# A change to a kernel

A Trainium2 kernel in raw Bass. Each change is traced through the code before it is run; then its result is given, and at the end why.

## The inputs

The reference program's inputs, by name, type and shape:

~~~text
x: float32 [4, 512, 512]
itok_BxS_13_99985: int32 [4, 512]
ctx_2048: float32 [4, 512, 512]
g_xattn: float32 [1]
g_ffn: float32 [1]
L0_ffn_gate_weight: float32 [64, 512]
L0_ffn_Wg: float32 [64, 352, 512]
L0_ffn_Wu: float32 [64, 352, 512]
L0_ffn_Wd: float32 [64, 512, 352]
L0_ffn_Sg: float32 [704, 512]
L0_ffn_Su: float32 [704, 512]
L0_ffn_Sd: float32 [512, 704]
~~~

## The kernel

This version passes the check below. Parts that the changes do not touch are left out, as marked.

~~~python
from contextlib import ExitStack
import concourse.bass as bass
from concourse import mybir
P = 128
ALU = mybir.AluOpType
ACT = mybir.ActivationFunctionType
F32 = mybir.dt.float32
F32R = mybir.dt.float32r
BF16 = mybir.dt.bfloat16
I32 = mybir.dt.int32
U32 = mybir.dt.uint32
X = mybir.AxisListType.X
T, H = 2048, 512
KH = H // P
NTOK = T // P
XE, XF = 4, 512
PER_EXPERT = 25000 // XE
NT = NTOK + XE - 1
E, M = 64, 352
MT = [P, P, M - 2 * P]
CAP = 192
HC = CAP // 2
TOPK, NG, TOPG = 6, 8, 3
GS = E // NG
MS = 704
MST = [P] * 4 + [96] * 2
MSO = [P * min(i, 4) + 96 * max(i - 4, 0) for i in range(6)]
EPS = 1e-5
RW = H + E + 1
FLOOR = -87.3365
BIG = 1e30
SKIP = 2 * T
NOSLOT = 32768
GROUP = 2
NGRP = NTOK // GROUP
GN = GROUP * P
WGU, WD = KH * 2 * M, 3 * H
WE = WGU + WD
SGU, SD = KH * 2 * MS, 6 * H
WX = XE * KH * XF
def at_least(engine, sem, value):
    if not isinstance(value, int) or value > 0:
        engine.wait_ge(sem, value)
def build(nc, x, tid, ctxT, g_x, g_f, gateT, wgu, wdA, wdB, sgu, sdA, sdB, out):
    x1_rows = nc.dram_tensor("x1_rows", [T, 2 * H], F32).ap()
    slots = nc.dram_tensor("slots", [E * CAP, RW], F32).ap()
    last_rows = nc.dram_tensor("last_rows", [E, H], F32).ap()
    ctx = ExitStack()
    with ctx:
        def sem(name):
            return ctx.enter_context(nc.semaphore(name))
        base = (nc.sbuf_base + 63) // 64 * 64
        top = [base]
        def sb(name, shape, dt, at=None):
            size = 1
            for d in shape[1:]:
                size *= d
            size *= 2 if dt == BF16 else 4
            size = (size + 31) // 32 * 32
            offset = top[0] if at is None else at
            t = nc.alloc_sbuf_tensor_at(name, shape, dt, offset=offset)
            if at is None:
                top[0] += size
            return t, offset, offset + size
        def keep(name, shape, dt):
            return sb(name, shape, dt)[0]
        ident = keep("ident", [P, P], F32)
        before = keep("before", [P, P], BF16)
# ... lines 69 to 88 left out
        def region(start):
            at = [start]
            def alloc(name, shape, dt):
                t, _, end = sb(name, shape, dt, at=at[0])
                at[0] = end
                return t
            return alloc
# ... lines 96 to 102 left out
        st6 = a("st6", [P, 2, 6], F32)
# ... lines 104 to 107 left out
        mvA = a("mvA", [P, 2, 2], F32)
# ... lines 109 to 150 left out
        b_ = region(xs_at + 4 * NTOK * RW)
# ... lines 152 to 159 left out
        EW = E + 2
        r_at = [raw_at]
        def ra(name, shape, dt, at=None):
            t, off, end = sb(name, shape, dt, at=r_at[0] if at is None else at)
            if at is None:
                r_at[0] = end
            return t, off
# ... lines 167 to 170 left out
        z4, z4_at = ra("z4", [P, NTOK, EW], F32)
        z5, z5_at = ra("z5", [P, NTOK, EW], F32)
        z7, z7_at = ra("z7", [P, NTOK, EW], F32)
        mask, _ = ra("mask", [P, NTOK, E], BF16)
        pre, _ = ra("pre", [P, NTOK + 1, E], BF16)
        g13r, _ = ra("g13r", [P, NTOK, NG + 5], F32)
        assert r_at[0] <= raw_end
        c_ = region(xs_at)
        xg = c_("xg", [HC, 2, 2, RW], F32)
        xT = c_("xT", [P, 2, 2, KH, CAP], F32R)
        c_ = region(hTg_at)
        actC = c_("actC", [P, 2, 2, 3, CAP], F32R)
        suC = c_("suC", [P, 3, CAP], F32)
        acC = c_("acC", [P, 3, CAP], F32)
        ot = c_("ot", [HC, 2, 2, H], F32)
        wcol = c_("wcol", [HC, 2, 2], F32)
        tokc = c_("tokc", [HC, 2, 2], U32)
        lastS = c_("lastS", [E, H], F32)
        fb = sb("fb", [P, NTOK, H], F32, at=xs_at)[0]
        print("SBUF", top[0], scratch)
        PS = ctx.enter_context(nc.psum_tensor("PS", [P, 8, H], F32))
        s_tid, s_gates, s_gatew = sem("tid_loaded"), sem("gates_loaded"), sem("gatew_loaded")
        s_wx = [sem(f"wx_loaded{e}") for e in range(XE)]
# ... lines 194 to 209 left out
        s_bn1, s_ag1, s_bn2, s_ag2 = sem("stats1"), sem("aggregate1"), sem("stats2"), sem("aggregate2")
# ... lines 211 to 221 left out
        s_tg2, s_ghi, s_glo = sem("h_group_turned"), sem("hTg_hi"), sem("hTg_lo")
        s_gu, s_suB, s_acB = sem("gateup_done"), sem("siluB_ready"), sem("actB_product")
        s_bhi, s_blo, s_dn = sem("actB_hi"), sem("actB_lo"), sem("downB_done")
        s_res = sem("shared_added")
        s_st = [sem(f"out_stored{i}") for i in range(2)]
        s_raw = [sem(f"expert_weights_loaded{i}") for i in range(2)]
        s_xg = [sem(f"expert_rows_loaded{i}") for i in range(2)]
        s_whi, s_wlo = sem("w_hi"), sem("w_lo")
        s_tx, s_xhi, s_xlo = sem("x_turned"), sem("xT_hi"), sem("xT_lo")
        s_cgu, s_csu, s_cac = sem("expert_gateup_done"), sem("expert_silu"), sem("expert_product")
        s_ahi, s_alo, s_cd = sem("expert_act_hi"), sem("expert_act_lo"), sem("expert_down_done")
        s_ot, s_wc = sem("expert_out_ready"), sem("slot_weights_ready")
        s_add = sem("rows_added")
        s_last = [sem(f"last_row_stored{i}") for i in range(2)]
        s_ll, s_f, s_fe, s_fa = sem("last_rows_loaded"), sem("over_done"), sem("over_copied"), sem("over_added")
        SH_CHUNKS = [(k * 2 * MS, 2 * MS, P) for k in range(KH)] + \
                    [(SGU + i * H, H, MST[i]) for i in range(6)]
        W_CHUNKS = [(k * 2 * M, 2 * M, P) for k in range(KH)] + \
                   [(WGU + i * H, H, MT[i]) for i in range(3)]
        x1_tiled = x1_rows.rearrange("(i p) h -> p i h", p=P)
        out_tiled = out.rearrange("(i p) h -> p i h", p=P)
        def w_part(par, part, lo, n, rows_=P):
            o = par * 2 * WE + (part * WGU + lo if lo < WGU else 2 * WGU + part * WD + lo - WGU)
            return parts[0:rows_, o:o + n]
        def sh_part(part, lo, n, rows_=P):
            o = part * (SGU + SD) + lo
            return parts[0:rows_, o:o + n]
        def wait_apart(engine, sem_, value):
            at_least(engine, sem_, value)
            if not isinstance(value, int):
                engine.sem_inc(s_apart, 1)
        CBANK = (6, 7, 2)
        block = ctx.enter_context(nc.Block())
        @block.sync
        def _(sp):
            sp.dma_start(tidi[:, :], tid).then_inc(s_tid, 16)
            for e in range(XE):
                sp.dma_start(raw[:, e * KH * XF:(e + 1) * KH * XF], ctxT[e]).then_inc(s_wx[e], 16)
            sp.dma_start(gates[:, 0:1], g_x.broadcast_to([P, 1])).then_inc(s_gates, 16)
            sp.dma_start(gates[:, 1:2], g_f.broadcast_to([P, 1])).then_inc(s_gates, 16)
            sp.dma_start(gate_w[:, :, :], gateT).then_inc(s_gatew, 16)
# ... lines 263 to 277 left out
            def b2_load(g, gp):
                if not (isinstance(g, int) and g < 2):
                    wait_apart(sp, s_st[gp], (g - gp) * 8)
                src = x1_rows[bass.ds(g * GN, GN), :].rearrange("(q p) h -> p q h", p=P)
                sp.dma_start(xrow[:, gp, :, :], src).then_inc(s_xr[gp], 16)
            def b2_store(g, gp):
                wait_apart(sp, s_res, GROUP * (g + 1))
                dst = out[bass.ds(g * GN, GN), :].rearrange("(q p) h -> p q h", p=P)
                sp.dma_start(dst, xrow[:, gp, :, 0:H]).then_inc(s_st[gp], 16)
# ... lines 287 to 292 left out
            def load_w(e, par):
                wait_apart(sp, s_wlo, 7 * (e - 1) if not isinstance(e, int) or e > 1 else 0)
                o = par * WE
                sp.dma_start(raw[:, o:o + WGU], wgu[bass.ds(e, 1)].rearrange("o p n -> (o p) n")).then_inc(s_raw[par], 16)
                sp.dma_start(raw[:, o + WGU:o + WGU + 2 * H], wdA[bass.ds(e, 1)].rearrange("o p n -> (o p) n")).then_inc(s_raw[par], 16)
                sp.dma_start(raw[0:MT[2], o + WGU + 2 * H:o + WE], wdB[bass.ds(e, 1)].rearrange("o p n -> (o p) n")).then_inc(s_raw[par], 16)
            def load_x(e, par):
                if not isinstance(e, int) or e > 1:
                    wait_apart(sp, s_tx, e - 1)
                    wait_apart(sp, s_wc, 2 * (e - 1))
                src = slots[bass.ds(e * CAP, CAP), :].rearrange("(c p) w -> p c w", p=HC)
                sp.dma_start(xg[:, par, :, :], src).then_inc(s_xg[par], 16)
# ... lines 305 to 320 left out
        def _(pool):
# ... lines 322 to 347 left out
            pool.wait_ge(s_list, 1)
            def rstdA(j):
                pool.wait_ge(s_var, j + 1)
                if j >= 2:
                    pool.wait_ge(s_hn, j - 1)
                pool.tensor_tensor(rsA[:, j % 2:j % 2 + 1], veA[:, j % 2:j % 2 + 1],
                                   minus_half[:, 0:1], ALU.pow).then_inc(s_rstd, 1)
            def gather(j):
                if j >= 2:
                    pool.wait_ge(s_x[j % 2], 16 * (j // 2))
                pool.indirect_dma_start(xs[:, j, :], None, x,
                                        bass.IndirectOffsetOnAxis(ap=list_g[:, j:j + 1], axis=0),
                                        bounds_check=T - 1, oob_is_err=False).then_inc(s_x[j % 2], 16)
            def rstd2(j):
                pool.wait_ge(s_var2, j + 1)
                if j >= 2:
                    pool.wait_ge(s_h2, j - 1)
                pool.tensor_tensor(rs2[:, j % 2:j % 2 + 1], ve2[:, j % 2:j % 2 + 1],
                                   minus_half[:, 0:1], ALU.pow).then_inc(s_rstd2, 1)
            def scatter(j):
                pool.wait_ge(s_h2, j + 1)
                pool.indirect_dma_start(x1_rows, bass.IndirectOffsetOnAxis(ap=list_s[:, j:j + 1], axis=0),
                                        yrow[:, j % 2, :], None, bounds_check=T - 1,
                                        oob_is_err=False).then_inc(s_x1s[j % 2], 16)
            AHEAD = 4
            for j in range(AHEAD):
                gather(j)
            rstdA(0)
            rstdA(1)
            for j in range(NT):
                if j + AHEAD < NT:
                    gather(j + AHEAD)
                if j + 2 < NT:
                    rstdA(j + 2)
                if j >= 1:
                    rstd2(j - 1)
                if j >= 2:
                    scatter(j - 2)
            scatter(NT - 2)
            rstd2(NT - 1)
            scatter(NT - 1)
            pool.wait_ge(s_x1s[0], 16 * ((NT + 1) // 2))
            pool.tensor_copy(rows[:, :, RW - 1:RW], tok_id[:, :].unsqueeze(2)).then_inc(s_row, 1)
# ... lines 391 to 395 left out
            for i in range(NTOK):
                for k in range(TOPK):
                    pool.indirect_dma_start(slots, bass.IndirectOffsetOnAxis(ap=slot_of[:, i, k:k + 1], axis=0),
                                            rows[:, i, :], None, bounds_check=E * CAP - 1,
                                            oob_is_err=False).then_inc(s_disp, 16)
            pool.wait_ge(s_st[0], 16 * NGRP // 2)
            pool.wait_ge(s_st[1], 16 * NGRP // 2)
            def add_rows(e, par):
                pool.wait_ge(s_wc, 2 * (e + 1))
                at_least(pool, s_add, 32 * e)
                for c in range(2):
                    wait_apart(pool, s_ot, 2 * e + c + 1)
                    pool.indirect_dma_start(out, bass.IndirectOffsetOnAxis(ap=tokc[:, par, c:c + 1], axis=0),
                                            ot[:, par, c, :], None, bounds_check=T - 1, oob_is_err=False,
                                            compute_op=ALU.add).then_inc(s_add, 16)
            add_rows(0, 0)
            add_rows(1, 1)
# ... lines 413 to 415 left out
            for r in range(4):
# ... lines 417 to 419 left out
                pool.dma_start(out_tiled[:, 4 * r:4 * r + 4, :], fb[:, 4 * r:4 * r + 4, :],
                               accum_op=ALU.add).then_inc(s_fa, 16)
            pool.wait_ge(s_fa, 64)
        @block.scalar
        def _(act):
# ... lines 425 to 430 left out
            def hi1(j, p):
                act.wait_ge(s_t1, j + 1)
                at_least(act, s_mm1, j - 1 if not isinstance(j, int) or j > 1 else 0)
                nc.scalar.activation(hT[:, p, 0].rearrange("p k n -> p (k n)"), PS[:, 0, :], ACT.Copy).then_inc(s_h1hi, 1)
            def stepA(j, p, more):
                act.wait_ge(s_mm1, j + 1)
                if not isinstance(j, int) or j > 1:
                    act.wait_ge(s_ac, j - 1)
                nc.scalar.activation(suA[:, p, :], PS[:, 2 + p, :], ACT.Silu).then_inc(s_su, 1)
                if more:
                    hi1(j + 1, 1 - p)
                act.wait_ge(s_t2, j + 1)
                if not isinstance(j, int) or j > 1:
                    act.wait_ge(s_mm2, j - 1)
                nc.scalar.activation(aT[:, p, 0].rearrange("p k n -> p (k n)"), PS[:, 1, :], ACT.Copy).then_inc(s_h2hi, 1)
# ... lines 446 to 467 left out
            def hiB(g, gp):
                for q in range(GROUP):
                    act.wait_ge(s_tg2, GROUP * g + q + 1)
                    if not isinstance(g, int) or g > 1:
                        act.wait_ge(s_gu, 6 * (g - 1))
                    elif g == 0:
                        act.wait_ge(s_lg, 4)
                    nc.scalar.activation(hTg[:, gp, 0, :, q * P:(q + 1) * P],
                                         PS[:, q, :].rearrange("p (k n) -> p k n", k=KH), ACT.Copy).then_inc(s_ghi, 1)
            def stepB(g, gp, more):
                for m in range(6):
                    n = 6 * g + m
                    r = MST[m]
                    act.wait_ge(s_gu, n + 1)
                    if not isinstance(g, int) or n > 1:
                        act.wait_ge(s_acB, n - 1)
                    nc.scalar.activation(suB[0:r, m % 2, :], PS[0:r, 2 + m % 2, 0:GN], ACT.Silu).then_inc(s_suB, 1)
                    act.wait_ge(s_acB, n + 1)
                    if not isinstance(g, int) or g > 0:
                        act.wait_ge(s_dn, GROUP * g)
                    nc.scalar.activation(actB[0:r, 0, m, :], acB[0:r, m % 2, :], ACT.Copy).then_inc(s_bhi, 1)
                if more:
                    hiB(g + 1, 1 - gp)
            def over_copy(c):
                act.wait_ge(s_ovT, c + 1)
                nc.scalar.activation(over_wT[:, 4 * c:4 * c + 4, :].rearrange("e i t -> e (i t)"),
                                     PS[0:E, 6 + c % 2, :], ACT.Copy).then_inc(s_ovTc, 1)
            hiB(0, 0)
            act.wait_ge(s_d, 1)
# ... lines 497 to 506 left out
            def hi_w(e, par, k):
                lo, n, r = W_CHUNKS[k]
                nc.scalar.activation(w_part(par, 0, lo, n, r), raw[0:r, par * WE + lo:par * WE + lo + n], ACT.Copy).then_inc(s_whi, 1)
            def wait_w(e, par):
                act.wait_ge(s_raw[par], (e - par) * 24 + 48)
                if not isinstance(e, int) or e > 1:
                    act.wait_ge(s_cd, 2 * (e - 1))
            def hi_x(e, par):
                act.wait_ge(s_tx, e + 1)
                if not isinstance(e, int) or e > 1:
                    act.wait_ge(s_cgu, 3 * (e - 1))
                for b_ in range(2):
                    nc.scalar.activation(xT[:, par, 0, 2 * b_:2 * b_ + 2, :].rearrange("p k n -> p (k n)"),
                                         PS[:, b_, 0:2 * CAP], ACT.Copy).then_inc(s_xhi, 1)
            def stepC(e, par, more):
                if more:
                    wait_w(e + 1, 1 - par)
                    hi_w(e + 1, 1 - par, 0)
                for m in range(3):
                    r = MT[m]
                    act.wait_ge(s_cgu, 3 * e + m + 1)
                    at_least(act, s_cac, 3 * e + m - 2 if not isinstance(e, int) or e > 0 else 0)
                    nc.scalar.activation(suC[0:r, m, :], PS[0:r, CBANK[m], 0:CAP], ACT.Silu).then_inc(s_csu, 1)
                    act.wait_ge(s_cac, 3 * e + m + 1)
                    if not isinstance(e, int) or e > 1:
                        act.wait_ge(s_cd, 2 * (e - 1))
                    nc.scalar.activation(actC[0:r, par, 0, m, :], acC[0:r, m, :], ACT.Copy).then_inc(s_ahi, 1)
                    if more:
                        for k in ((1, 2), (3, 4), (5, 6))[m]:
                            hi_w(e + 1, 1 - par, k)
                if more:
                    hi_x(e + 1, 1 - par)
                act.wait_ge(s_wc, 2 * (e + 1))
                if not isinstance(e, int) or e > 1:
                    act.wait_ge(s_add, 32 * (e - 1))
                    act.wait_ge(s_last[par], (e - par) * 8)
                for c in range(2):
                    act.wait_ge(s_cd, 2 * e + c + 1)
                    nc.scalar.activation(ot[:, par, c, :], PS[0:HC, 4 + c, :], ACT.Copy,
                                         scale=wcol[:, par, c:c + 1]).then_inc(s_ot, 1)
                act.wait_ge(s_ot, 2 * (e + 1))
                act.dma_start(last_rows[bass.ds(e, 1), :], ot[HC - 1:HC, par, 1, :]).then_inc(s_last[par], 16)
# ... lines 549 to 563 left out
            for i in range(NTOK):
                act.wait_ge(s_f, i + 1)
                nc.scalar.activation(fb[:, i, :], PS[:, i % 2, :], ACT.Copy).then_inc(s_fe, 1)
        @block.vector
        def _(dve):
            v = nc.vector
            count = [0]
            def link(ins):
                count[0] += 1
                ins.then_inc(v_a, 1)
                dve.wait_ge(v_a, count[0])
# ... lines 575 to 636 left out
            def bn1(j, p):
                dve.wait_ge(s_x[p], (j - p) * 8 + 16)
                v.bn_stats(st6[:, p, :], xs[:, bass.ds(j, 1), :].rearrange("p o h -> p (o h)")).then_inc(s_bn1, 1)
            def ve1(j, p):
                dve.wait_ge(s_ag1, j + 1)
                if not isinstance(j, int) or j > 1:
                    dve.wait_ge(s_rstd, j - 1)
                v.tensor_scalar(veA[:, p:p + 1], mvA[:, p, 1:2], EPS, None, ALU.add).then_inc(s_var, 1)
            def bn2(j, p):
                dve.wait_ge(s_x1, j + 1)
                v.bn_stats(st2[:, p, :], yrow[:, p, 0:H]).then_inc(s_bn2, 1)
            def var2(j, p):
                dve.wait_ge(s_ag2, j + 1)
                if not isinstance(j, int) or j > 1:
                    dve.wait_ge(s_rstd2, j - 1)
                v.tensor_scalar(ve2[:, p:p + 1], mv2[:, p, 1:2], EPS, None, ALU.add).then_inc(s_var2, 1)
            def norm2(j, p):
                dve.wait_ge(s_rstd2, j + 1)
                v.tensor_scalar(yrow[:, p, H:2 * H], yrow[:, p, 0:H], mv2[:, p, 0:1], rs2[:, p:p + 1],
                                ALU.subtract, ALU.mult).then_inc(s_h2, 1)
            def norm(j, p):
                dve.wait_ge(s_rstd, j + 1)
                if not isinstance(j, int) or j > 1:
                    dve.wait_ge(s_t1, j - 1)
                v.tensor_scalar(hn[:, p, :], xs[:, bass.ds(j, 1), :].rearrange("p o h -> p (o h)"),
                                mvA[:, p, 0:1], rsA[:, p:p + 1], ALU.subtract, ALU.mult).then_inc(s_hn, 1)
            def lo1(j, p):
                dve.wait_ge(s_h1hi, j + 1)
                v.tensor_tensor(hT[:, p, 1].rearrange("p k n -> p (k n)"), PS[:, 0, :],
                                hT[:, p, 0].rearrange("p k n -> p (k n)").bitcast(F32), ALU.subtract).then_inc(s_h1lo, 1)
            def product(j, p):
                dve.wait_ge(s_su, j + 1)
                if not isinstance(j, int) or j > 1:
                    dve.wait_ge(s_t2, j - 1)
                v.tensor_tensor(acA[:, p, :], PS[:, 2 + p, :], suA[:, p, :], ALU.mult).then_inc(s_ac, 1)
            def lo2(j, p):
                dve.wait_ge(s_h2hi, j + 1)
                v.tensor_tensor(aT[:, p, 1].rearrange("p k n -> p (k n)"), PS[:, 1, :],
                                aT[:, p, 0].rearrange("p k n -> p (k n)").bitcast(F32), ALU.subtract).then_inc(s_h2lo, 1)
            def resid(j, p):
                dve.wait_ge(s_mm2, j + 1)
                if not isinstance(j, int) or j > 1:
                    dve.wait_ge(s_x1s[p], (j - p) * 8)
                row = xs[:, bass.ds(j, 1), :].rearrange("p o h -> p (o h)")
                v.scalar_tensor_tensor(yrow[:, p, 0:H], PS[:, 4 + p, :], tg[:, 0:1], row, ALU.mult, ALU.add).then_inc(s_x1, 1)
            for j in range(2):
                bn1(j, j)
                dve.wait_ge(s_bn1, j + 1)
                v.bn_aggr(mvA[:, j, :], st6[:, j, :]).then_inc(s_ag1, 1)
                ve1(j, j)
            norm(0, 0)
            lo1(0, 0)
            def stepA(j, p, more, more2):
                q = 1 - p
                back = not isinstance(j, int) or j > 0
                back2 = not isinstance(j, int) or j > 1
                if more:
                    norm(j + 1, q)
                product(j, p)
                if back2:
                    norm2(j - 2, p)
                if more:
                    lo1(j + 1, q)
                if more2:
                    bn1(j + 2, p)
                if back:
                    resid(j - 1, q)
                    if more2:
                        dve.wait_ge(s_bn1, j + 3)
                    bn2(j - 1, q)
                elif more2:
                    dve.wait_ge(s_bn1, j + 3)
                if more2:
                    v.bn_aggr(mvA[:, p, :], st6[:, p, :]).then_inc(s_ag1, 1)
                    if back:
                        dve.wait_ge(s_bn2, j)
                    ve1(j + 2, p)
                elif back:
                    dve.wait_ge(s_bn2, j)
                if back:
                    v.bn_aggr(mv2[:, q, :], st2[:, q, :]).then_inc(s_ag2, 1)
                lo2(j, p)
                if back:
                    var2(j - 1, q)
            stepA(0, 0, True, True)
            stepA(1, 1, True, True)
            stepA(2, 0, True, True)
            with dve.Fori(0, (NT - 5) // 2) as it:
                stepA(2 * it + 3, 1, True, True)
                stepA(2 * it + 4, 0, True, True)
            stepA(NT - 2, 1, True, False)
            stepA(NT - 1, 0, False, False)
            norm2(NT - 2, 1)
            resid(NT - 1, 0)
            bn2(NT - 1, 0)
            dve.wait_ge(s_bn2, NT)
            v.bn_aggr(mv2[:, 0, :], st2[:, 0, :]).then_inc(s_ag2, 1)
            var2(NT - 1, 0)
            norm2(NT - 1, 0)
            for n_, (lo, n, r) in enumerate(SH_CHUNKS):
                dve.wait_ge(s_shhi, n_ + 1)
                v.tensor_tensor(sh_part(1, lo, n, r), raw[0:r, lo:lo + n],
                                sh_part(0, lo, n, r).bitcast(F32), ALU.subtract).then_inc(s_shlo, 1)
            for c in range(5):
                if c < 4:
# ... lines 742 to 750 left out
            def rlink(ins):
                rcount[0] += 1
                ins.then_inc(v_r, 1)
                dve.wait_ge(v_r, rcount[0])
            def by_tile(t, n=E):
                return t[:, :].unsqueeze(2).broadcast_to([P, NTOK, n])
            def by_expert(t):
                return t[:, :].unsqueeze(1).broadcast_to([P, NTOK, E])
            def each(op, *a_):
                for i in range(NTOK):
                    ins = op(i)
                rlink(ins)
            def r0():
                dve.wait_ge(s_lgc, 4)
                rlink(v.tensor_reduce(mx[:, :], logits[:, :, :], X, ALU.max))
                v.tensor_tensor(z0[:, :, 0:E], logits[:, :, :], by_tile(mx), ALU.subtract).then_inc(s_d, 1)
                dve.wait_ge(s_d, 1)
                v.memset(z4[:, :, E:EW], BIG)
                v.memset(g13[:, :, NG:NG + 5], BIG)
                rlink(v.tensor_scalar(z3[:, :, 0:E], z0[:, :, 0:E], FLOOR, None, ALU.max))
                rlink(v.tensor_reduce(g13[:, :, 0:NG], z3[:, :, 0:E].rearrange("p i (g s) -> p i g s", g=NG), X, ALU.max))
            def r1():
                each(lambda i: v.max(g8[:, i, :], g13[:, i, :]))
                each(lambda i: v.match_replace(g13r[:, i, :], g8[:, i, :], g13[:, i, :], -BIG))
                rlink(v.tensor_scalar(pen[:, :, :], g13r[:, :, 0:NG], -BIG, BIG, ALU.is_equal, ALU.mult))
                rlink(v.tensor_scalar(g8[:, :, :], pen[:, :, :], FLOOR, None, ALU.add))
                rlink(v.tensor_tensor(z4[:, :, 0:E].rearrange("p i (g s) -> p i g s", g=NG),
                                      z3[:, :, 0:E].rearrange("p i (g s) -> p i g s", g=NG),
                                      g8[:, :, :].unsqueeze(3).broadcast_to([P, NTOK, NG, GS]), ALU.min))
            def r2():
                each(lambda i: v.max(key8[:, i, :], z4[:, i, :]))
                each(lambda i: v.match_replace(z5[:, i, :], key8[:, i, :], z4[:, i, :], -BIG))
                v.memset(pre[:, 0, :], 0.0)
                rlink(v.tensor_scalar(mask[:, :, :], z5[:, :, 0:E], -BIG, None, ALU.is_equal))
            def r3():
                for i in range(NTOK):
                    rlink(v.tensor_tensor(pre[:, i + 1, :], pre[:, i, :], mask[:, i, :], ALU.add))
                v.memset(sm[:, :], 0.0).then_inc(s_pre, 1)
            def r4():
                dve.wait_ge(s_exp, 1)
                dve.wait_ge(s_pre, 1)
                rlink(v.tensor_reduce(sm[:, :], z1[:, :, 0:E], X, ALU.add))
                rlink(v.reciprocal(rc[:, :], sm[:, :]))
                rlink(v.tensor_tensor(z2[:, :, 0:E], z1[:, :, 0:E], by_tile(rc), ALU.mult))
                dve.wait_ge(s_cnt, 1)
                v.tensor_scalar(cm1[:, :], PS[:, 6, 0:E], -1.0, None, ALU.add).then_inc(s_cm1, 1)
# ... lines 797 to 812 left out
            def r6():
                rlink(v.tensor_tensor(z4[:, :, 0:E], mask[:, :, :], z0[:, :, 0:E], ALU.subtract))
                v.tensor_tensor(over_w[:, :, :], z4[:, :, 0:E], z2[:, :, 0:E], ALU.mult).then_inc(s_over, 1)
            pieces = [r0, r1, r2, r3, r4, r5, r6]
            def loB(g, gp):
                for q in range(GROUP):
                    dve.wait_ge(s_ghi, GROUP * g + q + 1)
                    v.tensor_tensor(hTg[:, gp, 1, :, q * P:(q + 1) * P], PS[:, q, :].rearrange("p (k n) -> p k n", k=KH),
                                    hTg[:, gp, 0, :, q * P:(q + 1) * P].bitcast(F32), ALU.subtract).then_inc(s_glo, 1)
            def residB(g, gp):
                for q in range(GROUP):
                    dve.wait_ge(s_dn, GROUP * g + q + 1)
                    v.scalar_tensor_tensor(xrow[:, gp, q, 0:H], PS[:, 4 + q, :], tg[:, 1:2], xrow[:, gp, q, 0:H],
                                           ALU.mult, ALU.add).then_inc(s_res, 1)
            def stepB(g, gp, more, routing=()):
                for m in range(6):
                    n, r = 6 * g + m, MST[m]
                    dve.wait_ge(s_suB, n + 1)
                    if not isinstance(g, int) or n > 1:
                        dve.wait_ge(s_bhi, n - 1)
                    v.tensor_tensor(acB[0:r, m % 2, :], PS[0:r, 2 + m % 2, GN:2 * GN], suB[0:r, m % 2, :], ALU.mult).then_inc(s_acB, 1)
                    dve.wait_ge(s_bhi, n + 1)
                    v.tensor_tensor(actB[0:r, 1, m, :], acB[0:r, m % 2, :], actB[0:r, 0, m, :].bitcast(F32),
# ... lines 836 to 849 left out
            stepB(NGRP - 1, 1, False)
            def lo_w(e, par, k):
                lo, n, r = W_CHUNKS[k]
                dve.wait_ge(s_whi, 7 * e + k + 1)
                v.tensor_tensor(w_part(par, 1, lo, n, r), raw[0:r, par * WE + lo:par * WE + lo + n],
                                w_part(par, 0, lo, n, r).bitcast(F32), ALU.subtract).then_inc(s_wlo, 1)
            def lo_x(e, par):
                for b_ in range(2):
                    dve.wait_ge(s_xhi, 2 * e + b_ + 1)
                    v.tensor_tensor(xT[:, par, 1, 2 * b_:2 * b_ + 2, :].rearrange("p k n -> p (k n)"), PS[:, b_, 0:2 * CAP],
                                    xT[:, par, 0, 2 * b_:2 * b_ + 2, :].rearrange("p k n -> p (k n)").bitcast(F32),
                                    ALU.subtract).then_inc(s_xlo, 1)
            def weights_of(e, par):
                dve.wait_ge(s_xg[par], (e - par) * 8 + 16)
                if not isinstance(e, int) or e > 1:
                    dve.wait_ge(s_add, 32 * (e - 1))
                    dve.wait_ge(s_ot, 2 * (e - 1))
                v.tensor_scalar(wcol[:, par, :], xg[:, par, :, bass.ds(e + H, 1)].rearrange("p c o -> p (c o)"),
                                tg[0:HC, 1:2], None, ALU.mult).then_inc(s_wc, 1)
                v.tensor_tensor(tokc[:, par, :], xg[:, par, :, RW - 1], last_skip[:, :], ALU.add).then_inc(s_wc, 1)
            def stepC(e, par, more):
                weights_of(e, par)
                for m in range(3):
                    r = MT[m]
                    dve.wait_ge(s_csu, 3 * e + m + 1)
                    if not isinstance(e, int) or e > 0:
                        dve.wait_ge(s_ahi, 3 * e + m - 2)
                    v.tensor_tensor(acC[0:r, m, :], PS[0:r, CBANK[m], CAP:2 * CAP], suC[0:r, m, :], ALU.mult).then_inc(s_cac, 1)
                    dve.wait_ge(s_ahi, 3 * e + m + 1)
                    v.tensor_tensor(actC[0:r, par, 1, m, :], acC[0:r, m, :], actC[0:r, par, 0, m, :].bitcast(F32),
                                    ALU.subtract).then_inc(s_alo, 1)
                    if more:
                        for k in ((0, 1), (2,), (3,))[m]:
                            lo_w(e + 1, 1 - par, k)
                if more:
                    lo_x(e + 1, 1 - par)
                    for k in range(KH, 7):
                        lo_w(e + 1, 1 - par, k)
            for k in range(KH):
                lo_w(0, 0, k)
            lo_x(0, 0)
            residB(NGRP - 1, 1)
# ... lines 892 to 901 left out
        def _(pe):
            mm = nc.tensor.matmul
            def split_product(dst, terms):
                for n, (ah, al, bh, bl) in enumerate(terms):
                    mm(dst, ah, bh, start=(n == 0), stop=False)
                    mm(dst, ah, bl, start=False, stop=False)
                    last = mm(dst, al, bh, start=False, stop=(n == len(terms) - 1))
                return last
# ... lines 910 to 912 left out
            mm(PS[:, 6, 0:64], ones[:, :], preA[:, :, 0:NTOK], start=False, stop=True)
            mm(PS[:, 6, 64:64 + XE], ones[:, :], preA[:, :, NTOK], start=True, stop=True).then_inc(s_cntA, 1)
            pe.wait_ge(s_place, 1)
            for i in range(NTOK):
                last = mm(PS[:, 7, 0:3 * NT], at_row[:, i, :], at_tile[:, i, :, :].rearrange("p c j -> p (c j)"),
                          start=(i == 0), stop=(i == NTOK - 1))
            last.then_inc(s_lmm, 1)
            def turn1(j, p):
                pe.wait_ge(s_hn, j + 1)
                if not isinstance(j, int) or j > 0:
                    pe.wait_ge(s_h1lo, j)
                for k in range(KH):
                    last = nc.tensor.transpose(PS[:, 0, k * P:(k + 1) * P], hn[:, p, k * P:(k + 1) * P], ident[:, :])
                last.then_inc(s_t1, 1)
            def weights_at(w0):
                return [(parts[:, bass.ds(w0 + k * XF, XF)], parts[:, bass.ds(w0 + (half + k * XF), XF)]) for k in range(KH)]
            def first(j, p):
                w0 = nc.tensor.value_load(tile_w[0:1, bass.ds(j, 1)], min_val=0, max_val=(XE - 1) * KH * XF)
                pe.wait_ge(s_h1lo, j + 1)
                if not isinstance(j, int) or j > 1:
                    pe.wait_ge(s_ac, j - 1)
                split_product(PS[:, 2 + p, :], [(hT[:, p, 0, k, :], hT[:, p, 1, k, :], wh, wl)
                                                for k, (wh, wl) in enumerate(weights_at(w0))]).then_inc(s_mm1, 1)
            def second(j, p):
                w0 = nc.tensor.value_load(tile_w[0:1, bass.ds(j, 1)], min_val=0, max_val=(XE - 1) * KH * XF)
                pe.wait_ge(s_h2lo, j + 1)
                if not isinstance(j, int) or j > 1:
                    pe.wait_ge(s_x1, j - 1)
                split_product(PS[:, 4 + p, :], [(aT[:, p, 0, k, :], aT[:, p, 1, k, :], wh, wl)
                                                for k, (wh, wl) in enumerate(weights_at(w0))]).then_inc(s_mm2, 1)
            def turn2(j, p):
                pe.wait_ge(s_ac, j + 1)
                if not isinstance(j, int) or j > 0:
                    pe.wait_ge(s_h2lo, j)
                for k in range(KH):
                    last = nc.tensor.transpose(PS[:, 1, k * P:(k + 1) * P], acA[:, p, k * P:(k + 1) * P], ident[:, :])
                last.then_inc(s_t2, 1)
            def stepA(j, p, more):
                first(j, p)
                if more:
                    turn1(j + 1, 1 - p)
                if not isinstance(j, int) or j > 0:
                    second(j - 1, 1 - p)
                turn2(j, p)
# ... lines 957 to 971 left out
            def turnB(c):
                pe.wait_ge(s_hl[c], 16)
                for k in range(KH):
                    if c > 0:
                        pe.wait_ge(s_hTf, KH * (c - 1) + k + 1)
                    for n in range(4):
                        last = nc.tensor.transpose(PS[:, k, n * P:(n + 1) * P], rows[:, 4 * c + n, k * P:(k + 1) * P], ident[:, :])
                    last.then_inc(s_tB, 1)
            def logit(c):
                if c > 1:
                    pe.wait_ge(s_lgT, c - 1)
                for k in range(KH):
                    pe.wait_ge(s_hTf, KH * c + k + 1)
                    last = mm(PS[0:E, 4 + c % 2, :], gate_w[:, k, :], hTf[:, c % 2, k, :], start=(k == 0), stop=(k == KH - 1))
                last.then_inc(s_lg, 1)
            def turn_logits(c):
                pe.wait_ge(s_lgT, c + 1)
                if c > 1:
                    pe.wait_ge(s_lgc, c - 1)
                for n in range(4):
                    last = nc.tensor.transpose(PS[:, 6 + c % 2, n * E:(n + 1) * E], lgT[:, c % 2, n * P:(n + 1) * P], ident[0:E, 0:E])
                last.then_inc(s_lgb, 1)
# ... lines 994 to 1001 left out
            def turn_group(g, gp):
                for q in range(GROUP):
                    if q == 0:
                        pe.wait_ge(s_xr[gp], (g - gp) * 8 + 16)
                    if isinstance(g, int) and g == 0:
                        pe.wait_ge(s_hTf, 4 * KH)
                    else:
                        pe.wait_ge(s_glo, GROUP * g + q - 1)
                    for k in range(KH):
                        last = nc.tensor.transpose(PS[:, q, k * P:(k + 1) * P], xrow[:, gp, q, H + k * P:H + (k + 1) * P], ident[:, :])
                    last.then_inc(s_tg2, 1)
            def gate_up(g, gp, m):
                n, r = 6 * g + m, MST[m]
                if not isinstance(g, int) or n > 1:
                    pe.wait_ge(s_acB, n - 1)
                for u in range(2):
                    terms = []
                    for k in range(KH):
                        lo = k * 2 * MS + u * MS + MSO[m]
                        terms.append((sh_part(0, lo, r), sh_part(1, lo, r), hTg[:, gp, 0, k, :], hTg[:, gp, 1, k, :]))
                    last = split_product(PS[0:r, 2 + m % 2, u * GN:(u + 1) * GN], terms)
                last.then_inc(s_gu, 1)
            def down(g, gp):
                def part(q, ms):
                    for m in ms:
                        r = MST[m]
                        lo = SGU + m * H
                        for pa, pb in ((0, 0), (0, 1), (1, 0)):
                            last = mm(PS[:, 4 + q, :], actB[0:r, pa, m, q * P:(q + 1) * P], sh_part(pb, lo, H, r),
                                      start=(m == 0 and pa == pb), stop=(m == 5 and pa == 1))
                    return last
# ... lines 1033 to 1040 left out
            def ranks():
                pe.wait_ge(s_pre, 1)
                pe.wait_ge(s_lgc, 4)
                mm(PS[:, 6, 0:E], ones[:, :], pre[:, NTOK, :], start=True, stop=True).then_inc(s_cnt, 1)
                pe.wait_ge(s_cm1, 1)
                for b_ in range(2):
                    dst = PS[:, 6 + b_, :]
                    mm(dst, before[:, :], mask[:, 8 * b_:8 * b_ + 8, :].rearrange("p i e -> p (i e)"), start=True, stop=False)
                    last = mm(dst, ones[:, :], pre[:, 8 * b_:8 * b_ + 8, :].rearrange("p i e -> p (i e)"), start=False, stop=True)
                last.then_inc(s_pos, 1)
            def turn_over():
                pe.wait_ge(s_over, 1)
                for c in range(4):
                    if c >= 2:
                        pe.wait_ge(s_ovTc, c - 1)
                    for n in range(4):
                        last = nc.tensor.transpose(PS[0:E, 6 + c % 2, n * P:(n + 1) * P], over_w[:, 4 * c + n, :], ident[:, :])
                    last.then_inc(s_ovT, 1)
            def turn_x(e, par):
                pe.wait_ge(s_xg[par], (e - par) * 8 + 16)
                if not isinstance(e, int) or e > 0:
                    pe.wait_ge(s_xlo, 2 * e)
                else:
                    pe.wait_ge(s_glo, GROUP * NGRP)
                for k in range(KH):
                    for c in range(2):
                        o = (k % 2) * CAP + c * HC
                        last = nc.tensor.transpose(PS[:, k // 2, o:o + HC], xg[:, par, c, k * P:(k + 1) * P], ident[0:HC, 0:HC])
                last.then_inc(s_tx, 1)
            def stepB(g, gp, more):
                for m in range(6):
                    gate_up(g, gp, m)
                if more:
                    turn_group(g + 1, 1 - gp)
                else:
                    turn_x(0, 0)
                down(g, gp)
# ... lines 1078 to 1092 left out
            pe.wait_ge(s_glo, GROUP * (NGRP - 1))
            stepB(NGRP - 2, 0, True)
            pe.wait_ge(s_glo, GROUP * NGRP)
            stepB(NGRP - 1, 1, False)
            def stepC(e, par, more):
                pe.wait_ge(s_xlo, 2 * (e + 1))
                pe.wait_ge(s_wlo, 7 * e + KH)
                for m in range(3):
                    r = MT[m]
                    if not isinstance(e, int) or e > 0:
                        pe.wait_ge(s_cac, 3 * e + m - 2)
                    for u in range(2):
                        terms = []
                        for k in range(KH):
                            lo = k * 2 * M + u * M + m * P
                            terms.append((w_part(par, 0, lo, r), w_part(par, 1, lo, r), xT[:, par, 0, k, :], xT[:, par, 1, k, :]))
                        last = split_product(PS[0:r, CBANK[m], u * CAP:(u + 1) * CAP], terms)
                    last.then_inc(s_cgu, 1)
                if more:
                    turn_x(e + 1, 1 - par)
                pe.wait_ge(s_wlo, 7 * (e + 1))
                if not isinstance(e, int) or e > 0:
                    pe.wait_ge(s_ot, 2 * e)
                else:
                    pe.wait_ge(s_res, NTOK)
                def part(c, ms):
                    for m in ms:
                        r = MT[m]
                        for pa, pb in ((0, 0), (0, 1), (1, 0)):
                            last = mm(PS[0:HC, 4 + c, :], actC[0:r, par, pa, m, c * HC:(c + 1) * HC],
                                      w_part(par, pb, WGU + m * H, H, r), start=(m == 0 and pa == pb), stop=(m == 2 and pa == 1))
                    return last
                pe.wait_ge(s_alo, 3 * e + 2)
                for c in range(2):
                    part(c, range(2))
                pe.wait_ge(s_alo, 3 * e + 3)
                for c in range(2):
                    part(c, [2]).then_inc(s_cd, 1)
# ... lines 1131 to 1140 left out
            pe.wait_ge(s_ovTc, 4)
            pe.wait_ge(s_cac, 3 * E)
            for i in range(NTOK):
                if i >= 2:
                    pe.wait_ge(s_fe, i - 1)
                mm(PS[:, i % 2, :], over_wT[:, i, :], lastS[:, :], start=True, stop=True).then_inc(s_f, 1)
_OUTS = [((4, 512, 512), "float32")]
def kernel(x, itok_BxS_13_99985, ctx_2048, g_xattn, g_ffn, L0_ffn_gate_weight, L0_ffn_Wg, L0_ffn_Wu,
# ... lines 1149 to 1152 left out
    def turned(w):
        w = np.asarray(w)
        n = w.ndim
        w = w.reshape(w.shape[:-1] + (w.shape[-1] // P, P))
        return np.moveaxis(np.moveaxis(w, -1, n - 2), -1, n - 1)
    def inner_tiles(w, whole):
        w = np.swapaxes(np.asarray(w), -1, -2)
        head = w[..., :whole * P, :].reshape(w.shape[:-2] + (whole, P, H))
        return np.moveaxis(head, -3, -2).reshape(w.shape[:-2] + (P, whole * H)), w[..., whole * P:, :]
# ... lines 1162 to 1177 left out
    args = [nc.dram_tensor(k, a.shape, mybir.dt.from_np(a.dtype), kind="ExternalInput").ap() for k, a in arrays.items()]
    out = nc.dram_tensor("out", (T, H), F32, kind="ExternalOutput").ap()
# ... lines 1180 to 1183 left out
~~~

## The check

Each version is built for the chip and then run in the instruction-level simulator with its race detector on. The run must end, and the outputs must be finite and agree with the reference within bounds. A version can fail by a data race, a semaphore race, a deadlock, NaN or inf, wrong values, a read of memory that it has not written, or a refusal by the build. The simulator fills memory that was never written with NaN and refuses most reads of bytes that still belong to an earlier tile.

## Change 1, to the kernel above

~~~diff
--- before.py
+++ after.py
@@ -177,11 +177,13 @@
         assert r_at[0] <= raw_end
         c_ = region(xs_at)
         xg = c_("xg", [HC, 2, 2, RW], F32)
-        xT = c_("xT", [P, 2, 2, KH, CAP], F32R)
+        xT = c_("xT", [P, 2, KH, 2, CAP], F32R)
+        suC = c_("suC", [P, 3, CAP], F32)
+        acC = c_("acC", [P, 3, CAP], F32)
+        guC = c_("guC", [P, 3, 2, CAP], F32)
         c_ = region(hTg_at)
         actC = c_("actC", [P, 2, 2, 3, CAP], F32R)
-        suC = c_("suC", [P, 3, CAP], F32)
-        acC = c_("acC", [P, 3, CAP], F32)
+        xlC = c_("xlC", [P, 3, 2, CAP], F32)
         ot = c_("ot", [HC, 2, 2, H], F32)
         wcol = c_("wcol", [HC, 2, 2], F32)
         tokc = c_("tokc", [HC, 2, 2], U32)
@@ -228,6 +230,7 @@
         s_xg = [sem(f"expert_rows_loaded{i}") for i in range(2)]
         s_whi, s_wlo = sem("w_hi"), sem("w_lo")
         s_tx, s_xhi, s_xlo = sem("x_turned"), sem("xT_hi"), sem("xT_lo")
+        s_cxlc, s_cg = sem("x_lo_part_copied"), sem("expert_gateup_summed")
         s_cgu, s_csu, s_cac = sem("expert_gateup_done"), sem("expert_silu"), sem("expert_product")
         s_ahi, s_alo, s_cd = sem("expert_act_hi"), sem("expert_act_lo"), sem("expert_down_done")
         s_ot, s_wc = sem("expert_out_ready"), sem("slot_weights_ready")
@@ -250,7 +253,9 @@
             at_least(engine, sem_, value)
             if not isinstance(value, int):
                 engine.sem_inc(s_apart, 1)
-        CBANK = (6, 7, 2)
+        def cbank(par, m):
+            b0 = (6, 2)[(3 * par + m) % 2]
+            return slice(b0, b0 + 2)
         block = ctx.enter_context(nc.Block())
         @block.sync
         def _(sp):
@@ -369,16 +374,17 @@
                 pool.indirect_dma_start(x1_rows, bass.IndirectOffsetOnAxis(ap=list_s[:, j:j + 1], axis=0),
                                         yrow[:, j % 2, :], None, bounds_check=T - 1,
                                         oob_is_err=False).then_inc(s_x1s[j % 2], 16)
-            AHEAD = 4
+            AHEAD = 5
             for j in range(AHEAD):
                 gather(j)
             rstdA(0)
             rstdA(1)
+            rstdA(2)
             for j in range(NT):
                 if j + AHEAD < NT:
                     gather(j + AHEAD)
-                if j + 2 < NT:
-                    rstdA(j + 2)
+                if j + 3 < NT:
+                    rstdA(j + 3)
                 if j >= 1:
                     rstd2(j - 1)
                 if j >= 2:
@@ -516,8 +522,8 @@
                 if not isinstance(e, int) or e > 1:
                     act.wait_ge(s_cgu, 3 * (e - 1))
                 for b_ in range(2):
-                    nc.scalar.activation(xT[:, par, 0, 2 * b_:2 * b_ + 2, :].rearrange("p k n -> p (k n)"),
-                                         PS[:, b_, 0:2 * CAP], ACT.Copy).then_inc(s_xhi, 1)
+                    nc.scalar.activation(xT[:, par, 2 * b_:2 * b_ + 2, 0, :],
+                                         PS[:, b_, 0:2 * CAP].rearrange("p (k n) -> p k n", k=2), ACT.Copy).then_inc(s_xhi, 1)
             def stepC(e, par, more):
                 if more:
                     wait_w(e + 1, 1 - par)
@@ -525,8 +531,11 @@
                 for m in range(3):
                     r = MT[m]
                     act.wait_ge(s_cgu, 3 * e + m + 1)
+                    at_least(act, s_cg, 3 * e + m - 2 if not isinstance(e, int) or e > 0 else 0)
+                    nc.scalar.activation(xlC[0:r, m, :, :], PS[0:r, cbank(par, m), CAP:2 * CAP], ACT.Copy).then_inc(s_cxlc, 1)
+                    act.wait_ge(s_cg, 3 * e + m + 1)
                     at_least(act, s_cac, 3 * e + m - 2 if not isinstance(e, int) or e > 0 else 0)
-                    nc.scalar.activation(suC[0:r, m, :], PS[0:r, CBANK[m], 0:CAP], ACT.Silu).then_inc(s_csu, 1)
+                    nc.scalar.activation(suC[0:r, m, :], guC[0:r, m, 0, :], ACT.Silu).then_inc(s_csu, 1)
                     act.wait_ge(s_cac, 3 * e + m + 1)
                     if not isinstance(e, int) or e > 1:
                         act.wait_ge(s_cd, 2 * (e - 1))
@@ -679,38 +688,40 @@
                     dve.wait_ge(s_x1s[p], (j - p) * 8)
                 row = xs[:, bass.ds(j, 1), :].rearrange("p o h -> p (o h)")
                 v.scalar_tensor_tensor(yrow[:, p, 0:H], PS[:, 4 + p, :], tg[:, 0:1], row, ALU.mult, ALU.add).then_inc(s_x1, 1)
-            for j in range(2):
-                bn1(j, j)
+            for j in range(3):
+                bn1(j, j % 2)
                 dve.wait_ge(s_bn1, j + 1)
-                v.bn_aggr(mvA[:, j, :], st6[:, j, :]).then_inc(s_ag1, 1)
-                ve1(j, j)
-            norm(0, 0)
-            lo1(0, 0)
-            def stepA(j, p, more, more2):
+                v.bn_aggr(mvA[:, j % 2, :], st6[:, j % 2, :]).then_inc(s_ag1, 1)
+                ve1(j, j % 2)
+                if j < 2:
+                    norm(j, j)
+                if j == 0:
+                    lo1(0, 0)
+            def stepA(j, p, more, more2, more3):
                 q = 1 - p
                 back = not isinstance(j, int) or j > 0
                 back2 = not isinstance(j, int) or j > 1
-                if more:
-                    norm(j + 1, q)
                 product(j, p)
-                if back2:
-                    norm2(j - 2, p)
                 if more:
                     lo1(j + 1, q)
                 if more2:
-                    bn1(j + 2, p)
+                    norm(j + 2, p)
+                if back2:
+                    norm2(j - 2, p)
+                if more3:
+                    bn1(j + 3, q)
                 if back:
                     resid(j - 1, q)
-                    if more2:
-                        dve.wait_ge(s_bn1, j + 3)
+                    if more3:
+                        dve.wait_ge(s_bn1, j + 4)
                     bn2(j - 1, q)
-                elif more2:
-                    dve.wait_ge(s_bn1, j + 3)
-                if more2:
-                    v.bn_aggr(mvA[:, p, :], st6[:, p, :]).then_inc(s_ag1, 1)
+                elif more3:
+                    dve.wait_ge(s_bn1, j + 4)
+                if more3:
+                    v.bn_aggr(mvA[:, q, :], st6[:, q, :]).then_inc(s_ag1, 1)
                     if back:
                         dve.wait_ge(s_bn2, j)
-                    ve1(j + 2, p)
+                    ve1(j + 3, q)
                 elif back:
                     dve.wait_ge(s_bn2, j)
                 if back:
@@ -718,14 +729,14 @@
                 lo2(j, p)
                 if back:
                     var2(j - 1, q)
-            stepA(0, 0, True, True)
-            stepA(1, 1, True, True)
-            stepA(2, 0, True, True)
-            with dve.Fori(0, (NT - 5) // 2) as it:
-                stepA(2 * it + 3, 1, True, True)
-                stepA(2 * it + 4, 0, True, True)
-            stepA(NT - 2, 1, True, False)
-            stepA(NT - 1, 0, False, False)
+            for j in range(4):
+                stepA(j, j % 2, True, True, True)
+            with dve.Fori(0, (NT - 7) // 2) as it:
+                for p in range(2):
+                    stepA(2 * it + 4 + p, p, True, True, True)
+            stepA(NT - 3, 0, True, True, False)
+            stepA(NT - 2, 1, True, False, False)
+            stepA(NT - 1, 0, False, False, False)
             norm2(NT - 2, 1)
             resid(NT - 1, 0)
             bn2(NT - 1, 0)
@@ -856,8 +867,9 @@
             def lo_x(e, par):
                 for b_ in range(2):
                     dve.wait_ge(s_xhi, 2 * e + b_ + 1)
-                    v.tensor_tensor(xT[:, par, 1, 2 * b_:2 * b_ + 2, :].rearrange("p k n -> p (k n)"), PS[:, b_, 0:2 * CAP],
-                                    xT[:, par, 0, 2 * b_:2 * b_ + 2, :].rearrange("p k n -> p (k n)").bitcast(F32),
+                    v.tensor_tensor(xT[:, par, 2 * b_:2 * b_ + 2, 1, :],
+                                    PS[:, b_, 0:2 * CAP].rearrange("p (k n) -> p k n", k=2),
+                                    xT[:, par, 2 * b_:2 * b_ + 2, 0, :].bitcast(F32),
                                     ALU.subtract).then_inc(s_xlo, 1)
             def weights_of(e, par):
                 dve.wait_ge(s_xg[par], (e - par) * 8 + 16)
@@ -871,15 +883,22 @@
                 weights_of(e, par)
                 for m in range(3):
                     r = MT[m]
+                    dve.wait_ge(s_cxlc, 3 * e + m + 1)
+                    if not isinstance(e, int) or e > 0:
+                        dve.wait_ge(s_cac, 3 * e + m - 2)
+                    v.tensor_tensor(guC[0:r, m, :, :], PS[0:r, cbank(par, m), 0:CAP], xlC[0:r, m, :, :],
+                                    ALU.add).then_inc(s_cg, 1)
+                    if more and m < 2:
+                        lo_w(e + 1, 1 - par, m)
                     dve.wait_ge(s_csu, 3 * e + m + 1)
                     if not isinstance(e, int) or e > 0:
                         dve.wait_ge(s_ahi, 3 * e + m - 2)
-                    v.tensor_tensor(acC[0:r, m, :], PS[0:r, CBANK[m], CAP:2 * CAP], suC[0:r, m, :], ALU.mult).then_inc(s_cac, 1)
+                    v.tensor_tensor(acC[0:r, m, :], guC[0:r, m, 1, :], suC[0:r, m, :], ALU.mult).then_inc(s_cac, 1)
                     dve.wait_ge(s_ahi, 3 * e + m + 1)
                     v.tensor_tensor(actC[0:r, par, 1, m, :], acC[0:r, m, :], actC[0:r, par, 0, m, :].bitcast(F32),
                                     ALU.subtract).then_inc(s_alo, 1)
                     if more:
-                        for k in ((0, 1), (2,), (3,))[m]:
+                        for k in ((), (2,), (3,))[m]:
                             lo_w(e + 1, 1 - par, k)
                 if more:
                     lo_x(e + 1, 1 - par)
@@ -1099,14 +1118,16 @@
                 pe.wait_ge(s_wlo, 7 * e + KH)
                 for m in range(3):
                     r = MT[m]
-                    if not isinstance(e, int) or e > 0:
-                        pe.wait_ge(s_cac, 3 * e + m - 2)
+                    if not isinstance(e, int) or e > 0 or m > 1:
+                        pe.wait_ge(s_cg, 3 * e + m - 1)
+                    b0 = cbank(par, m).start
                     for u in range(2):
-                        terms = []
                         for k in range(KH):
                             lo = k * 2 * M + u * M + m * P
-                            terms.append((w_part(par, 0, lo, r), w_part(par, 1, lo, r), xT[:, par, 0, k, :], xT[:, par, 1, k, :]))
-                        last = split_product(PS[0:r, CBANK[m], u * CAP:(u + 1) * CAP], terms)
+                            mm(PS[0:r, b0 + u, 0:2 * CAP], w_part(par, 0, lo, r),
+                               xT[:, par, k, :, :].rearrange("p t n -> p (t n)"), start=(k == 0), stop=False)
+                            last = mm(PS[0:r, b0 + u, 0:CAP], w_part(par, 1, lo, r), xT[:, par, k, 0, :],
+                                      start=False, stop=(k == KH - 1))
                     last.then_inc(s_cgu, 1)
                 if more:
                     turn_x(e + 1, 1 - par)
~~~

### Trace

1. Hunks in order.
- SBUF: `xT` becomes [P,2,KH,2,CAP]; `suC`, `acC` and new `guC` go to the `xs_at` region; new `xlC` goes to the `hTg_at` region.
- New semaphores `s_cxlc`, `s_cg`.
- `cbank(par, m)` gives bank pairs 6-7 or 2-3.
- Pool: `AHEAD` 5, `rstdA(2)` in the prologue, `rstdA(j + 3)` in the loop.
- ACT `hi_x`: new `xT` indices. ACT `stepC`: copy into `xlC`, Silu reads `guC`.
- DVE prologue of three tiles; `stepA` reordered; new loop bounds.
- DVE `lo_x` indices; `stepC` add into `guC`; `lo_w` moved.
- PE `stepC`: waits on `s_cg`, two matmuls per k.

2. Space. The `xs_at` region spans 4·16·577 = 36928 B, up to `b_`. New use: xg 9248 (9232 padded) + xT 12288 + suC 2304 + acC 2304 + guC 4608 = 30752 B, which fits. The `hTg_at` region loses 4608 B and gains `xlC` at 4608 B, so `ot` onward keeps its offsets. `xlC` takes the bytes that `suC` and `acC` had.

3. Moved buffers: can `suC`, `acC`, `guC` overwrite `rows` or `xs` while these are read? Their first write follows `s_cgu` ≥ 1, which follows `turn_x(0,0)` and its `s_xg` wait. The wait before the first `load_x` is left out. `fb` (32768 B at `xs_at`) now covers them. It is written after `s_f`, behind `pe.wait_ge(s_cac, 3 * E)`, and the PE has already waited on the last `s_alo`. The last reads are therefore complete.

4. Gathers. NT = 19. `gather(4)` waits `s_x[0]` ≥ 32, met by gathers 0 and 2, so there is one DMA in flight per semaphore. `bn1(j + 3)` in `stepA(j)` needs gather j+3, issued at pool trip j−2 or in the prologue. That is early enough.

5. Phase A deadlock? Pool order: rstdA 0, 1, 2, then per trip rstdA(j+3), rstd2(j−1), scatter(j−2).
- `rstdA(2)` waits `s_var` ≥ 3 and `s_hn` ≥ 1; both come from the DVE prologue, and `ve1(2)` waits `s_rstd` ≥ 1.
- Trip j: `rstdA(j+3)` needs ve1(j+3) in `stepA(j)` and `s_hn` ≥ j+2 (norm(j+1), in stepA(j−1)).
- In `stepA(j)`: norm(j+2) needs rstdA(j+2), pool trip j−1, which needs stepA(j−1). norm2(j−2) needs rstd2(j−2), trip j−1, which needs var2(j−2) at the end of stepA(j−1).
- resid(j−1) waits `s_x1s[q]` ≥ (j−1−q)·8, i.e. scatter(j−3), trip j−1, which needs norm2(j−3) in stepA(j−1).
- With PE: norm(j+2) waits `s_t1` ≥ j+1 (turn1(j)), met because lo1(j) ran earlier. lo1(j+1) needs hi1(j+1), turn1(j+1), norm(j+1) from the previous step.
- Every dependency points backward.

6. Loop count. Steps 0-3, then 6 trips covering 4 to 15 with parity p = j%2, then 16, 17, 18. The last bn1 is 15+3 = 18 and the last norm is 16+2 = 18. All 19 tiles are covered.

7. `mvA` and `st6` reuse. VectorE's queue is in order, but the Trainium skill (VectorE: DVE Perf Modes) states that the drain is no visibility fence between consecutive ops, so each reuse needs a wait.
- Loop: `bn_aggr(mvA[:, q])` for tile j+3 overwrites what norm(j+1) and ve1(j+1) read. norm(j+1) is complete: lo1(j+1) earlier in the step waited `s_h1hi` ≥ j+2, behind turn1(j+1), behind `s_hn` ≥ j+2. ve1(j+1) is covered by norm(j+2)'s `s_rstd` wait.
- Prologue j=2: the write of `mvA[:,0]` follows lo1(0,0), whose wait chain includes `s_hn` ≥ 1.
- `bn1(j+3, q)` overwrites `st6[:, q]` read by bn_aggr(j+1), and `ve1` waited `s_ag1` ≥ j+2.
- `rsA` is guarded by the unchanged `s_hn` ≥ j−1, and `hn[:, p]` by `s_t1`.
- norm2(j−2) still precedes scatter through `s_h2`. It reads `mv2[:, p]`, which is next written in stepA(j+1) after resid(j) waited on scatter(j−2).
- No open pair remains.

8. Arithmetic. Columns 0:192 hold wh·xh + wl·xh; columns 192:384 hold wh·xl. `guC` is their sum, the same three terms as `split_product`. Only k=0 has `start`, once per bank, and it writes all 384 columns, so later matmuls accumulate. 384 ≤ 512. `xT[:, par, k, :, :]` is contiguous over (t n). Bank b0 holds gate and b0+1 up, which matches `guC[.., 0, :]` for Silu and `guC[.., 1, :]` for the product.

9. Bank rotation. With n = 3e+m, (3·par+m)%2 = n%2, so n=0 uses 6-7, n=1 uses 2-3, n=2 uses 6-7, n=3 uses 2-3. The PE waits `s_cg` ≥ n−1, the add of n−2, the last reader of that pair. ACT's read precedes it through `s_cxlc`, so ACT and DVE never share a bank at once. The DVE add has a single PSUM input. The last n = 191 waits 190.

10. First use of banks 2-3 and 6-7. n=1 has no `s_cg` wait. Phase B's readers are the acB products of n_B = 46 (bank 2) and 47 (bank 3), plus the Silu before them. The PE waited `s_xlo` ≥ 2, and `lo_x(0,0)` follows `stepB(NGRP − 1, 1, False)` on DVE, where `dve.wait_ge(s_bhi, n + 1)` implies `s_acB` ≥ 48. Those reads are complete. Banks 6-7 are entered at e=0 behind the same waits; their routing readers r4/r5 lie earlier in the DVE stream, partly left out.

11. New buffers.
- `xlC[m]` is written by ACT after `s_cg` ≥ n−2, the add of n−3 that read it. It is read after `s_cxlc` ≥ n+1.
- `guC[m]` is written after `s_cac` ≥ n−2; product n−3 waited on `s_csu`, so the Silu read is also done. Silu waits `s_cg` ≥ n+1. The product waits `s_csu` ≥ n+1, which implies the add completed.
- Rows 0:r match on every access (96 for m=2).
- With a register e, these waits run in the loop at values ≥ 1.

12. Phase C deadlock? `lo_w(e+1, 0)` at m=0 needs hi_w(0), issued at the top of ACT's `stepC`. `lo_w(e+1, 1)` at m=1 needs hi_w(1), issued after ACT's m=0. k=2 and k=3 follow as before. The order 0..6 is kept, so `s_wlo` counts hold: 7 per expert. DVE's weights_of(e) waits `s_add` ≥ 32(e−1), which does not depend on expert e. `wait_w(e+1)` needs `s_cd` ≥ 2e and load_w(e+1), gated by `s_wlo` ≥ 7e, both from expert e−1. `lo_w` overwrites weights of expert e−1 only after `s_whi`, behind that `s_cd` wait. `xT` reuse stays behind `s_cgu` ≥ 3(e−1).

13. Build limits. Two more semaphores are added; the total cannot be counted from the printed lines. The two-bank PSUM operands use an explicit bank dimension of one tensor within a partition row.

14. Weighing. No certain fault was found. The riskiest new access is the PE write into banks 2-3 at n=1 without an `s_cg` wait, closed by `pe.wait_ge(s_xlo, 2 * (e + 1))` through the DVE's `s_bhi` wait. Next come the same-engine `mvA` overwrite, closed by lo1's chain, and register or semaphore pressure at build. The version is expected to pass.

Verdict before the run: it passes the check (chance of passing: 77 in 100).

### Result

The version passed the check.

## Why change 1 passed

A near version failed with a data race:

~~~text
PsumBankConflict: PSUM bank conflict (core 0): Activation READ(PS) and the earlier PE WRITE(PS) both use PSUM bank 6, partitions 0-31, and nothing orders them: the earlier instruction is PE instruction #2268 and engine Activation is only synchronized with PE instructions through #2264.
Prior Instruction I-5729 :  PE Matmult out=[dt.float32@PS_set+3072:[[4096, 128], [1, 192]]] in=[dt.float32r@xT_139_set+1152:[[3072, 128], [1, 192]], dt.float32r@parts_64_set+4928:[[17408, 128], [1, 128]]] start_tensor_calc=False stop_tensor_calc=True tile_size=(128, 128) tile_position=(0, 0) 
[cut]
~~~

From that version to this one:

~~~diff
--- before.py
+++ after.py
@@ -231,5 +231,5 @@
         s_whi, s_wlo = sem("w_hi"), sem("w_lo")
         s_tx, s_xhi, s_xlo = sem("x_turned"), sem("xT_hi"), sem("xT_lo")
-        s_cxl, s_cxlc, s_cg = sem("x_lo_part_done"), sem("x_lo_part_copied"), sem("expert_gateup_summed")
+        s_cxlc, s_cg = sem("x_lo_part_copied"), sem("expert_gateup_summed")
         s_cgu, s_csu, s_cac = sem("expert_gateup_done"), sem("expert_silu"), sem("expert_product")
         s_ahi, s_alo, s_cd = sem("expert_act_hi"), sem("expert_act_lo"), sem("expert_down_done")
@@ -531,5 +531,5 @@
                 for m in range(3):
                     r = MT[m]
-                    act.wait_ge(s_cxl, 3 * e + m + 1)
+                    act.wait_ge(s_cgu, 3 * e + m + 1)
                     at_least(act, s_cg, 3 * e + m - 2 if not isinstance(e, int) or e > 0 else 0)
                     nc.scalar.activation(xlC[0:r, m, :, :], PS[0:r, cbank(par, m), CAP:2 * CAP], ACT.Copy).then_inc(s_cxlc, 1)
@@ -884,5 +884,4 @@
                 for m in range(3):
                     r = MT[m]
-                    dve.wait_ge(s_cgu, 3 * e + m + 1)
                     dve.wait_ge(s_cxlc, 3 * e + m + 1)
                     if not isinstance(e, int) or e > 0:
@@ -1126,10 +1125,6 @@
                         for k in range(KH):
                             lo = k * 2 * M + u * M + m * P
-                            last = mm(PS[0:r, b0 + u, 0:2 * CAP], w_part(par, 0, lo, r),
-                                      xT[:, par, k, :, :].rearrange("p t n -> p (t n)"), start=(k == 0), stop=False)
-                    last.then_inc(s_cxl, 1)
-                    for u in range(2):
-                        for k in range(KH):
-                            lo = k * 2 * M + u * M + m * P
+                            mm(PS[0:r, b0 + u, 0:2 * CAP], w_part(par, 0, lo, r),
+                               xT[:, par, k, :, :].rearrange("p t n -> p (t n)"), start=(k == 0), stop=False)
                             last = mm(PS[0:r, b0 + u, 0:CAP], w_part(par, 1, lo, r), xT[:, par, k, 0, :],
                                       start=False, stop=(k == KH - 1))
~~~

The most fragile access is the new ScalarE copy `xlC[0:r, m, :, :]` from `PS[0:r, cbank(par, m), CAP:2 * CAP]`. It reads columns 192:384 of banks whose columns 0:192 also receive the `w_part(par, 1, lo, r)` matmuls. The deciding rule comes from the Trainium skill (PSUM — Partial Sum Buffer): two engines on one bank and quadrant at once collide even on disjoint columns, so the guard goes by bank.

The guard here is `act.wait_ge(s_cgu, 3 * e + m + 1)`, a line the earlier kernel already had ahead of its Silu. `s_cgu` is raised by the last of the 16 matmuls of that m, and the same page has matmuls complete in program order, so both banks are finished. The DVE add inherits this through `s_cxlc`.

The near version waited on `s_cxl`, raised after the eight wide matmuls only, while eight matmuls into `0:CAP` followed. The message fits: I-5729 writes 192 columns of bank 6 with `stop_tensor_calc=True`, and #2268 lies four instructions after #2264, the four k steps of u = 0. The reader is named only as an Activation read. That count makes #2264 the last wide matmul, the one that raised `s_cxl`, and the `xlC` copy is the ScalarE read behind that wait. On a chip (not run) that page predicts a collision error and possibly wrong reads.

The trace in hindsight. The forecast was right. Step 9 came nearest the deciding risk: it ordered the PE's reuse behind `s_cg` and ACT before DVE through `s_cxlc`. But no step quoted `act.wait_ge(s_cgu, 3 * e + m + 1)` as the guard of the `xlC` copy, and step 14 ranked the n=1 write above it. Steps 3 and 10 rested partly on left-out lines: the first `load_x` wait and the last readers of banks 6-7. Step 2 gave no writer-order check for the old `hTg` bytes under `xlC`. The pass settles the semaphore doubt of step 13 and the register doubt of step 14, and shows no race at those places in the simulator; the chip was not run.

To carry over. When a change lets ScalarE or VectorE read part of a PSUM bank that an accumulation group writes, check that its semaphore is raised by the last matmul into that bank or by a later one, or by another engine's instruction behind a wait for such a matmul (as `s_cxlc` here), not by the last matmul into the columns it reads while others into that bank follow.
